# A change to a kernel

A Trainium2 kernel in raw Bass. Each change is traced through the code before it is run; then its result is given, and at the end why.

## The inputs

From the reference program:

~~~python
kernel_name = 'mk_vit_tower_cls_d1_tok_img512_r4_f68a9a'
~~~

The reference program's inputs, by name, type and shape:

~~~text
x: float32 [8, 32, 32, 29]
cls_tok: float32 [1, 1, 128]
L0_tok_W: float32 [29, 128]
L0_attn_qkv_w: float32 [384, 128]
L0_attn_qkv_b: float32 [384]
L0_attn_out_w: float32 [128, 128]
L0_attn_out_b: float32 [128]
L0_ffn_ln1_g: float32 [128]
L0_ffn_ln1_b: float32 [128]
L0_ffn_wq: float32 [128, 128]
L0_ffn_wk: float32 [128, 128]
L0_ffn_wv: float32 [128, 128]
L0_ffn_wo: float32 [128, 128]
L0_ffn_ln2_g: float32 [128]
L0_ffn_ln2_b: float32 [128]
L0_ffn_wr: float32 [128, 64]
L0_ffn_w1: float32 [64, 128, 512]
L0_ffn_b1: float32 [64, 512]
L0_ffn_w2: float32 [64, 512, 128]
L0_ffn_b2: float32 [64, 128]
~~~

## The kernel

This version passes the check below. Parts that the changes do not touch are left out, as marked.

~~~python
from contextlib import ExitStack
import numpy as np
import concourse.bass as bass
from concourse import mybir
ALU = mybir.AluOpType
ACT = mybir.ActivationFunctionType
AX_X = mybir.AxisListType.X
F32 = mybir.dt.float32
F32R = mybir.dt.float32r
BF16 = mybir.dt.bfloat16
I32 = mybir.dt.int32
U32 = mybir.dt.uint32
P = 128
D = 128
H = 8
C = D // H
B = 8
S = 1024
NC = S // P
NT = NC + 1
F_IN = 29
E = 64
F = 512
FC = F // P
TOPK = 2
CAP = 2 * (B * (S + 1) * TOPK // E)
SLOTS = E * CAP
SC = CAP // P
EPS = 1e-5
SCALE = 1.0 / C ** 0.5
def later(n):
    return not (isinstance(n, int) and n == 0)
OUT_OF_BOUNDS = float(1 << 20)
# ... lines 34 to 41 stand in the diff
STEP = {
    "tv7": 2, "ct0": 3, "ct1": 4, "oc": 5, "o0": 6, "o1": 7,
    "stat0a": 7, "stat0b": 8, "stat0c": 9,
    "e0": 14, "e1": 15, "stat1a": 16, "stat1b": 17, "stat1c": 18,
    "n1": 22, "n2": 22, "n3": 22, "n4": 23, "n5": 23, "n6": 24, "n7": 24, "n8": 25, "n0": 26,
    "nt0": 24, "nt1": 26, "q0": 28, "k0": 29, "q1": 31, "k1": 32, "ntc": 34, "qc": 36, "ck": 38,
    "cc": 39, "vc": 47, "v0": 48, "v1": 50,
    "cq0": 52, "cmaxa": 52, "cq1": 53, "cmaxb": 53, "cexp": 55, "pt": 60, "co": 61, "cf": 63,
# ... lines 50 to 52 left out
EARLY = {
    "n1": 13, "n2": 14, "n3": 15, "n4": 16, "n5": 17, "n6": 18, "n7": 20, "n8": 21, "n0": 22,
    "nt0": 18, "q0": 20, "k0": 22, "nt1": 23, "q1": 26, "k1": 29, "ntc": 30, "qc": 31, "ck": 34, "cc": 36,
}
def step(name, k):
    return EARLY.get(name, STEP[name]) if k in (1, 2) else STEP[name]
FINISH = ("tv7", "ct0", "ct1", "oc", "o0", "o1")
EMBED = ("e0", "e1")
PREPARE = ("nt0", "q0", "k0", "nt1", "q1", "k1", "ntc", "qc", "ck", "cc", "vc", "v0", "v1",
           "cq0", "cq1", "pt", "co", "cf")
ROUTE = ("xa", "xb", "xc", "lga", "lgb", "posa", "posb")
def turns(k, prev, nxt):
# ... lines 65 to 73 left out
    order.sort(key=lambda o: (o[0], o[1], rank.get(o[2], 0)))
# ... lines 75 to 87 left out
        before = sum(len(c) for c in CYCLE)
# ... lines 89 to 101 left out
def build(nc, x, cls_tok, pe, tokW, wq1, wk1, wv1, bq1, bk1, bv1, wo1, bo1,
# ... lines 103 to 105 left out
    with ctx:
# ... lines 107 to 112 left out
        slots_in = nc.dram_tensor("slots_in", [SLOTS, ROW], F32).ap()
# ... lines 114 to 119 left out
        ones_bf = sb("ones_bf", [P, P], BF16)
# ... lines 121 to 141 left out
        zero = sb("zero", [P, SC * ROW])
        xT = sb("xT", [F_IN, S])
        hb = sb("hb", [P, 2, NT, D])
        G = sb("G", [P, 2, NT, D])
# ... lines 146 to 153 left out
        qst = sb("qst", [P, H // 2, S], F32R)
        kst = sb("kst", [P, H // 2, S], F32R)
# ... lines 156 to 180 left out
        x2w = sb("x2w", [P, NT, ROW])
        x2 = x2w[:, :, 0:D]
        x2z = sb("x2z", [P, NT, ROW])
# ... lines 184 to 187 left out
        e1 = sb("e1", [P, TOPK, NT])
        oh = sb("oh", [P, TOPK, NT, E])
# ... lines 190 to 192 left out
        pk = sb("pk", [P, TOPK, NT])
        keep = sb("keep", [P, TOPK, NT])
        rt = sb("rt", [P, 12, NT])
        sidx = sb("sidx", [P, NT, TOPK], U32)
# ... lines 197 to 206 left out
        yout = [hb[:, 0, 0:4, :], hb[:, 1, 0:4, :]]
        three = NT * D
        flat = [t[:, :, :].rearrange("p c d -> p (c d)") for t in (N, nT, ctxT)]
        flat += [hb[:, i].rearrange("p c d -> p (c d)") for i in range(2)]
# ... lines 211 to 216 left out
        gain = [flat[2 * b:2 * b + 2] for b in range(B)]
        keepers = [t[:, :, :].rearrange("p a s -> p (a s)")[:, three * i:three * (i + 1)].bitcast(F32)
                   for t in (qst, kst) for i in range(3)]
        keepers += [G[:, i].rearrange("p c d -> p (c d)") for i in range(2)]
        vtick = sb("vtick", [P, 1])
        consts = sb("consts", [P, 5, NT])
        tick = sb("tick", [P, 1])
# ... lines 224 to 227 left out
        ps = psum("ps", [P, 6, 512])
        psV = psum("psV", [P, 512])
        psX = psum("psX", [P, 512])
        x4 = psX[:, :].rearrange("p (c d) -> p c d", d=D)
        xcol = psX[:, 0:1]
        xhc = psX[:, 0:NC * H]
        xrow = psX[0:1, 0:D]
        xm = psX[0:NC, 0:P]
        xav = psX[:, 0:2 * P]
        names = """const clear minus cls init zeroed attended x
            xfull xfree stk0 stk1 stk2 stk3 mrow0 mrow1 p1 p1u mr p2 exp av avs pd pe ut
            st ln lnlink bothlink biased hi qclink ohr ohp bd cm ce cmk ctx x2 gd ge tok rlink consts ohs runlink oh scat sidx gated rden x2g pcs normg normn x2f res resd0 resd1
            wa0 wa1 wb0 wb1 bb0 bb1 xi0 xi1 tp xt xh wh ws hp gl yp yo yst0 yst1 done
            lp la lc lx lvar lpow lsm lohs lz lacc tick mc mk blank kept yl0 yl1 yl2 yl3 yl4 yl5 yl6 yl7 both whole out""".split()
        s = {n: sem("s_" + n) for n in names}
        LN_LINKS, BOTH_LINKS, QC_LINKS, R_LINKS, RUN_LINKS = 6, 9, 7, 10, 10
        CONSTS = 27
        Z_LINKS = 25
        STK = 16 * (12 + 2)
        U_HEAD = 2 * NC
        T_ATT = H * NC
        CLEAR = TOPK * TOT // CAP // (2 * B - 4)
        UNITS = 2 * T_ATT
        TAKEN_0 = 1024
        LP = {n: i + 1 for i, n in enumerate(("tv", "oc", "ct0", "ct1", "o0", "o1", "xa", "xc", "lga", "lgc", "xb",
                                              "lgb", "posa", "posb"))}
        def bank_free(u):
            before = u - 3 if u >= 3 else max(v for v in range(UNITS) if v % 3 == u) - UNITS
            return before + 1
        def slots(eng, slot):
            slot(Slot(0, 0, prev=False))
            with eng.Fori(0, B // 2 - 1) as r:
# ... lines 260 to 262 left out
            for k in (1, 2, 3):
                slot(Slot(B // 2 - 1, k, nxt=k < 3, done=True))
        def chain(eng, name, links, count):
            seen = [0]
            def link(ins):
# ... lines 268 to 270 left out
                eng.wait_ge(s[name], links * count + seen[0])
# ... lines 272 to 274 left out
        def _(sp):
            loads = [(ident[:, :], ident_d), (headmask[:, :], headmask_d), (headmaskT[:, :], headmaskT_d),
# ... lines 277 to 280 left out
                     (bo[:, :], bo1.broadcast_to([P, D])), (g1[:, :], ln1g), (c1[:, :], ln1b),
                     (g2[:, :], ln2g.broadcast_to([P, D])), (c2[:, :], ln2b.broadcast_to([P, D])),
                     (wrt[:, :], wr), (lower[:, :], lower_d), (b1t[:, :, :], b1), (token[:, :], token_d)]
            assert len(loads) == CONSTS
            for dst, src in loads:
                sp.dma_start(dst, src).then_inc(s["const"], 16)
            sp.wait_ge(s["clear"], 1)
            sp.dma_start(clst[0:1, :], cls_tok).then_inc(s["cls"], 16)
            sp.dma_start(xT[:, :], x[:, 0:S]).then_inc(s["x"], 16)
            sp.wait_ge(s["init"], 3)
            for h in range(H):
                p0 = HALF * (h % 2) + GRP
                sp.dma_start(kst[p0:p0 + 1, h // 2, :].bitcast(F32), mT[:, 0, :].bitcast(F32)).then_inc(s["minus"], 16)
            def load_tokens(b):
                sp.dma_start(xT[:, :], x[:, bass.ds(b * S, S)]).then_inc(s["x"], 16)
            def stack(p, z=None):
                for p0 in (GRP, HALF + GRP):
                    sp.dma_start(qst[p0:p0 + 1, p, :].bitcast(F32), zrow[:, :]).then_inc(s["stk%d" % p], 16)
                if z is not None:
                    sp.wait_ge(s["xfree"], z.turn("k1") + 1)
# ... lines 301 to 312 left out
            def sp_slot(z):
                if z.nxt and z.k in (3, 0):
                    load_tokens(2 * (z.pair + 1) if z.k == 3 else 2 * z.pair + 1)
                if z.prev:
                    sp.wait_ge(s["p2"], UNITS * z.n)
# ... lines 318 to 320 left out
                if z.prev and z.k in (3, 0) and z.nxt:
                    b = 2 * z.pair if z.k == 3 else 2 * z.pair - 1
                    sp.wait_ge(s["res"], b + 1)
                    sp.dma_start(stream[bass.ds(b * NT * P, NT * P), :].rearrange("(c p) d -> p c d", p=P),
                                 G[:, (z.k + 1) % 2, :, :]).then_inc(s["resd%d" % ((z.k + 1) % 2)], 16)
                sp.wait_ge(s["xfree"], z.turn("tm5") + 1)
                maxima_rows(4)
                if z.nxt:
                    for p in range(2):
                        sp.wait_ge(s["p2"], UNITS * z.n + 4 * NC * (p + 1))
# ... lines 331 to 333 left out
                if z.nxt:
                    sp.wait_ge(s["p2"], UNITS * z.n + 12 * NC)
# ... lines 336 to 343 left out
            sp.wait_ge(s["xfree"], z.turn("k1") + 1)
# ... lines 345 to 351 left out
            for i in range(2):
                sp.wait_ge(s["resd%d" % i], 16 * (B // 2 - 1))
            sp.wait_ge(s["p2"], UNITS * 2 * B)
            for b in range(B - 2):
                sp.dma_start(keepers[b].rearrange("p (c d) -> p c d", d=D),
                             stream[b * TOK:(b + 1) * TOK, :].rearrange("(c p) d -> p c d", p=P)
                             ).then_inc(s["kept"], 16)
            def load_up(e, i):
                sp.wait_ge(s["ws"], e + 1)
                sp.dma_start(w1t[i], w1[bass.ds(e * D, D), :]).then_inc(s["wa%d" % i], 16)
# ... lines 362 to 364 left out
            sp.wait_ge(s["scat"], 16 * B * NT * TOPK)
            def load_slots(e, i):
                sp.wait_ge(s["tp"], e + 1)
                sp.wait_ge(s["mc"], e + 1)
                sp.dma_start(xflat[i], slots_in[bass.ds(e * CAP, CAP), :].rearrange("(p c) d -> p (c d)", p=P)
                             ).then_inc(s["xi%d" % i], 16)
            def load_down(e, i):
                sp.wait_ge(s["yp"], e + 1)
                sp.wait_ge(s["yo"], e + 1)
                sp.dma_start(w2t[i], w2[bass.ds(e * P, P), :].rearrange("p (f d) -> p f d", d=D)).then_inc(
                    s["wb%d" % i], 16)
                sp.dma_start(b2t[i], b2[bass.ds(e, 1), :].broadcast_to([P, D])).then_inc(s["bb%d" % i], 16)
# ... lines 377 to 387 left out
            for b in range(B):
                for k in range(TOPK):
# ... lines 390 to 392 left out
            for b in range(B):
                sp.wait_ge(s["whole"], b + 1)
                rows = gain[b][0].rearrange("p (c d) -> p c d", d=D)
                sp.dma_start(out[b, 1:S + 1, :].rearrange("(c p) d -> p c d", p=P), rows[:, 1:NT, :]
                             ).then_inc(s["out"], 16)
                sp.dma_start(out[b, 0:1, :], rows[0:1, 0, :]).then_inc(s["out"], 16)
# ... lines 399 to 410 stand in the diff
                u = U_HEAD * h + 2 * c + i
                if u >= 3 or later(n):
                    pe_.wait_ge(s["p1u"], UNITS * n + (TAKEN_0 + bank_free(u)))
# ... lines 414 to 419 stand in the diff
                pe_.transpose(xm, mr[:, h, :].bitcast(F32), ident[:, :]).then_inc(s["xfull"], 1)
            def scores(n, h, c, i):
                u = U_HEAD * h + 2 * c + i
                if c == 0 and i == 0 and h % 2 == 0:
                    for r in range(2):
                        pe_.wait_ge(s["mrow%d" % r], 16 * (n * (H // 2) + h // 2 + 1))
                if u >= 3 or later(n):
                    pe_.wait_ge(s["exp"], UNITS * n + bank_free(u))
                half = slice(HALF * (h % 2), HALF * (h % 2) + HALF)
                pe_.matmul(ps[:, u % 3, :], kst[half, h // 2, c * P:(c + 1) * P],
                           qst[half, h // 2, 512 * i:512 * i + 512], start=True, stop=True).then_inc(s["p2"], 1)
            def values(n, w, h, c):
                t = NC * h + c
                pe_.wait_ge(s["exp"], UNITS * n + 2 * t + 2)
# ... lines 434 to 444 left out
            def prepare(z, name):
# ... lines 446 to 448 left out
                if name in ("e0", "e1"):
# ... lines 450 to 455 left out
                elif name in ("nt0", "nt1"):
# ... lines 457 to 460 left out
                elif name == "ntc":
                    pe_.wait_ge(s["normn"], NT * j + NT)
                    mm = pe_.transpose(psX[:, 0:P], N[:, 0, :], ident[:, :])
                elif name == "qc":
                    pe_.matmul(psX[:, 0:1], wq[:, a, :], nT[:, 0, 0:1], start=True, stop=True)
                    mm = pe_.matmul(psX[:, 1:2], wk[:, a, :], nT[:, 0, 0:1], start=True, stop=True)
                elif name in ("q0", "q1", "k0", "k1"):
# ... lines 468 to 524 left out
            def route(z, name):
# ... lines 526 to 539 left out
                elif name in ("posa", "posb"):
                    if name == "posa":
                        pe_.wait_ge(s["oh"], b + 1)
                    for i, c in enumerate(range(1, NT) if name == "posa" else (0,)):
                        o = psX[:, i * E:(i + 1) * E]
                        pe_.matmul(o, lower[:, :], ohs[:, c, :], start=True, stop=False)
                        mm = pe_.matmul(o, ones_bf[:, :], run[:, c, :], start=False, stop=True)
                mm.then_inc(s["xfull"], 1)
            def pe_slot(z):
                n = z.n
                w = z.k % 2
                for h in range(H):
                    for c in range(NC):
                        t = NC * h + c
                        for i in range(2):
                            if h + 3 < H:
# ... lines 556 to 561 stand in the diff
                        elif h >= 1:
                            values(n, w, h - 1, NC + c - LAG)
                        elif z.prev:
                            values(z.n - 1, 1 - w, H - 1, NC + c - LAG)
                        if c == 1 and h + 2 < H:
                            turn_maxima(z, n, h + 2, "tm%d" % (h + 2))
# ... lines 568 to 574 left out
                            if z.prev and t == step(name, z.k):
                                finish(z, name)
                        for name in EMBED + PREPARE:
                            if name in z.names and t == step(name, z.k):
                                prepare(z, name)
                        for name in ROUTE:
# ... lines 581 to 588 stand in the diff
                    for i in range(2):
                        maxima(0, h, c, i)
                if h < 2:
                    turn_maxima(z, 0, h, "tm%d" % h)
            slots(pe_, pe_slot)
            z = Outside(2 * B)
            for c in range(NC - LAG, NC):
                values(z.n - 1, 1, H - 1, c)
            last = 2 * B
            pe_.wait_ge(s["xfree"], z.base)
            pe_.wait_ge(s["p1u"], UNITS * last + TAKEN_0)
            pe_.wait_ge(s["avs"], last * H)
            for i in range(2):
# ... lines 602 to 607 stand in the diff
                    mm = pe_.transpose(ps[:, 1 + i, c * P:(c + 1) * P],
                                       U[:, 1, 4 * i + c, :, :].rearrange("p h c -> p (h c)"), ident[:, :])
                mm.then_inc(s["lp"], 1)
            for i in range(2):
                pe_.wait_ge(s["lc" if i else "la"], 1)
                for c in range(4):
                    mm = pe_.matmul(ps[:, 4 + i, c * P:(c + 1) * P], ctxT[:, 1 + 4 * i + c, :], wo[:, 1, :],
                                    start=True, stop=True)
                mm.then_inc(s["lp"], 1)
            def tokens_to_columns(chunks, bank):
                for i, c in enumerate(chunks):
                    mm = pe_.transpose(ps[:, bank, i * P:(i + 1) * P], xz[:, c, :], ident[:, :])
                mm.then_inc(s["lp"], 1)
            def logits(chunks, bank):
# ... lines 622 to 627 stand in the diff
            pe_.wait_ge(s["la"], 2)
# ... lines 629 to 638 stand in the diff
            rest = ps[:, 5, :].rearrange("p (c e) -> p c e", e=E)
            pe_.matmul(rest, ones_bf[:, :], before.broadcast_to([P, NC, E]), start=True, stop=False)
            for c in range(NC):
                pe_.matmul(rest[:, c:, :], ones_bf[:, :], ohs[:, c:c + 1, :].broadcast_to([P, NC - c, E]),
                           start=False, stop=False)
            for c in range(NC):
                mm = pe_.matmul(rest[:, c, :], lower[:, :], ohs[:, c + 1, :], start=False, stop=(c == NC - 1))
            mm.then_inc(s["lp"], 1)
# ... lines 647 to 652 stand in the diff
            def turn_slots(e, g, i):
                pe_.wait_ge(s["xi%d" % i], 16 * g + 16)
                pe_.wait_ge(s["xt"], e + 1)
                for c in range(SC):
                    mm = pe_.transpose(psX[:, c * P:(c + 1) * P], xin[i][:, c, 0:D], ident[:, :])
                mm.then_inc(s["tp"], 1)
            def up(e, g, i):
                pe_.wait_ge(s["xt"], e + 2)
                pe_.wait_ge(s["ws"], e + 3)
                for f in range(FC):
                    pe_.wait_ge(s["gl"], FC * e + f + 1)
                    pe_.matmul(ps[:, f, :], w1h[i][:, f:F:FC], xh[i], start=True, stop=False)
                    pe_.matmul(ps[:, f, :], w1l[i][:, f:F:FC], xh[i], start=False, stop=False)
                    pe_.matmul(ps[:, f, :], w1h[i][:, f:F:FC], xl[i], start=False, stop=True).then_inc(s["hp"], 1)
            def down(e, g, i):
# ... lines 668 to 670 left out
                for c in range(SC):
                    for f in range(FC):
                        mm = pe_.matmul(ps[:, 4 + i, c * P:(c + 1) * P], hid[i][:, f, c * P:(c + 1) * P],
# ... lines 674 to 689 left out
        def _(act):
            act.wait_ge(s["const"], 16 * CONSTS)
# ... lines 692 to 702 left out
            def prepare(z, name):
# ... lines 704 to 729 left out
                elif name in ("q0", "q1", "k0", "k1"):
# ... lines 731 to 735 left out
                    act.activation(dst[:, 512 * i:512 * i + 512], psX[:, :], ACT.Identity,
                                   bias=bias[:, 0:1] if a == 0 else 0.0).then_inc(s["hi"], 1)
# ... lines 738 to 770 left out
            def act_slot(z):
                n = z.n
                for h in range(H):
                    for c in range(NC):
                        t = NC * h + c
                        for i in range(2):
                            act.wait_ge(s["p2"], UNITS * n + 2 * t + i + 1)
# ... lines 778 to 811 left out
            act.wait_ge(s["lp"], LP["ct0"])
            act.activation(ctxT[:, 1:5, :].rearrange("p c s -> p (c s)"), ps[:, 1, :], ACT.Copy).then_inc(s["la"], 1)
            act.wait_ge(s["lp"], LP["xa"])
            act.activation(ctxT[:, 1:5, :].rearrange("p c s -> p (c s)"), ps[:, 0, :], ACT.Copy).then_inc(s["la"], 1)
            act.wait_ge(s["lp"], LP["xc"])
            act.activation(ctxT[:, 0, :], ps[:, 3, 0:P], ACT.Copy).then_inc(s["la"], 1)
            act.wait_ge(s["lp"], LP["xb"])
            act.activation(ctxT[:, 5:9, :].rearrange("p c s -> p (c s)"), ps[:, 1, :], ACT.Copy).then_inc(s["la"], 1)
            act.wait_ge(s["gd"], B)
            act.activation(rt[:, 1, :], rt[:, 0, :], ACT.Exp).then_inc(s["ge"], 1)
            act.sem_inc(s["gl"], FC)
            with act.Fori(0, E // 2) as g:
                for i in range(2):
                    e = 2 * g + i
                    act.wait_ge(s["yp"], e + 1)
                    for f in range(FC):
                        act.wait_ge(s["hp"], FC * (e + 2) + f + 1)
                        act.activation(hid[i][:, f, :], ps[:, f, :],
                                       ACT.Gelu_apprx_tanh, bias=b1t[:, f, bass.ds(e, 1)]).then_inc(s["gl"], 1)
        @block.vector
        def _(dve):
            dve.sem_inc(s["p1u"], TAKEN_0)
            dve.memset(zero[:, :], 0.0)
            dve.memset(clst[:, :], 0.0).then_inc(s["clear"], 1)
# ... lines 836 to 838 left out
            dve.memset(vt[:, :, :, :, :], 0.0).then_inc(s["clear"], 1)
            dve.wait_ge(s["clear"], 2)
# ... lines 841 to 847 left out
            dve.memset(mT[:, :, :].bitcast(F32), -1.0).then_inc(s["init"], 1)
            dve.wait_ge(s["const"], 16 * CONSTS)
            dve.wait_ge(s["cls"], 16)
            def maxima(n, w, h, c, i):
                u = U_HEAD * h + 2 * c + i
                dve.wait_ge(s["p1"], UNITS * n + u + 1)
                dve.tensor_reduce(mxu[:, w, h, c, i:i + 1], ps[:, 3 + u % 3, :], AX_X, ALU.max).then_inc(s["p1u"], 1)
            def row_maxima(n, w, h):
                dve.wait_ge(s["p1u"], UNITS * n + (TAKEN_0 + U_HEAD * (h + 1)))
# ... lines 857 to 874 left out
            def statistics(src, count, part, both=False):
                if part == 0 and later(count):
                    dve.wait_ge(s["ln"], count)
                for c in range(3 * part, 3 * part + 3):
                    ins = dve.bn_stats(st[:, c, :], src[:, c, :])
                if part == 2:
                    ins.then_inc(s["st"], 2 if both else 1)
            def prepare(z, name, link):
                j = z.n + 1
                a, w = (z.k + 1) % 4 // 2, (z.k + 1) % 2
                if name.startswith("stat1"):
                    part = "abc".index(name[5])
                    if part == 0:
                        dve.wait_ge(s["xfree"], z.turn("e1") + 1)
                    statistics(hb[:, w], 0 if z.start else 2 * z.n + 1, part)
                    return
                if name == "cmaxa":
                    dve.wait_ge(s["xfree"], z.turn("cq0") + 1)
                    dve.tensor_reduce(csc[:, 1:2], pc[:, 0:512], AX_X, ALU.max)
                    return
                if name == "cmaxb":
                    dve.wait_ge(s["xfree"], z.turn("cq1") + 1)
# ... lines 897 to 902 left out
                if name in ("e0", "e1"):
                    i = int(name[1])
                    if i == 0:
                        if later(z.pair) or z.k == 3:
                            dve.wait_ge(s["res"], 2 * z.pair + 1 if z.k == 3 else 2 * z.pair)
# ... lines 908 to 920 left out
                elif name in ("q0", "q1", "k0", "k1"):
                    i = int(name[1])
                    cs = slice(512 * i, 512 * i + 512)
                    hi, lo, bias = (qh, ql, bq) if name[0] == "q" else (kh, kl, bk)
                    dve.wait_ge(s["hi"], 4 * j + (1 if name[0] == "q" else 2) + 2 * i)
                    dve.scalar_tensor_tensor(lo[:, cs], psX[:, :], bias[:, 0:1] if a == 0 else 0.0,
                                             hi[:, cs].bitcast(F32), ALU.add, ALU.subtract).then_inc(s["xfree"], 1)
# ... lines 928 to 940 left out
                elif name == "co":
                    dve.tensor_tensor(cm[:, :], psX[:, 0:D], headmaskT[:, :], ALU.mult).then_inc(s["xfree"], 1)
                    dve.sem_inc(s["cmk"], 1)
# ... lines 944 to 962 left out
            def route(z, name, link):
# ... lines 964 to 1004 left out
                elif name == "routb":
# ... lines 1006 to 1008 left out
                    ins.then_inc(s["sidx"], 1)
# ... lines 1010 to 1012 left out
                elif name == "routc":
# ... lines 1014 to 1016 left out
                    dve.wait_ge(s["sidx"], b + 1)
# ... lines 1018 to 1088 left out
            dve.wait_ge(s["lp"], LP["tv"])
# ... lines 1090 to 1095 left out
            dve.wait_ge(s["lp"], LP["oc"])
            dve.wait_ge(s["normg"], B)
            dve.tensor_tensor(row[0:1, 0, :], ps[0:1, 3, 0:D], row[0:1, 0, :], ALU.add).then_inc(s["lacc"], 1)
            dve.wait_ge(s["lp"], LP["ct1"])
            dve.tensor_copy(ctxT[:, 5:9, :].rearrange("p c s -> p (c s)"), ps[:, 2, :]).then_inc(s["lc"], 1)
            dve.wait_ge(s["ln"], 2 * z.n - 1)
            dve.wait_ge(s["normn"], NT * z.n)
            dve.wait_ge(s["lacc"], 1)
            dve.bn_stats(st[:, 0, :], row[:, 0, :])
            for i in range(2):
                dve.wait_ge(s["lp"], LP["o%d" % i])
                cs = slice(1 + 4 * i, 5 + 4 * i)
                dve.tensor_tensor(row[:, cs, :], columns[i], row[:, cs, :], ALU.add).then_inc(s["lacc"], 1)
                dve.wait_ge(s["lacc"], 2 + i)
# ... lines 1110 to 1119 left out
            dve.tensor_tensor(v[0], v[5], v[7], ALU.add).then_inc(s["lvar"], 1)
            dve.wait_ge(s["lpow"], 1)
            dve.tensor_tensor(v[3], v[6], v[4], ALU.mult).then_inc(s["lsm"], 1)
            dve.wait_ge(s["lsm"], 1)
            def scaled(lo, hi):
# ... lines 1125 to 1131 left out
                dve.tensor_tensor(xz[:, lo:hi, :], xz[:, lo:hi, :], c2[:, :].unsqueeze(1).broadcast_to(wide),
                                  ALU.add).then_inc(s["lx"], 1)
            scaled(0, 5)
            scaled(5, NT)
            dve.wait_ge(s["ohp"], B - 1)
            lgs = [ps[:, 4, 0:E]] + [ps[:, 2, i * E:(i + 1) * E] for i in range(4)]
            lgs += [ps[:, 3, i * E:(i + 1) * E] for i in range(4)]
            dve.tensor_copy(vtick[:, :], ones_f[:, :])
            for some, name in ((range(0, 5), "lgc"), (range(5, NT), "lgb")):
                dve.wait_ge(s["lp"], LP[name])
                for c in some:
                    ins = dve.max(mv[:, c, :], lgs[c])
                link(ins)
                for c in some:
# ... lines 1146 to 1148 left out
            for k in range(TOPK):
                ins = dve.scalar_tensor_tensor(e1[:, k, :], mi[:, :, k], 1.0, valid[:, :], ALU.add, ALU.mult)
            link(ins)
            for k in range(TOPK):
                ins = dve.tensor_tensor(oh[:, k, :, :], iota1[:, :].unsqueeze(1).broadcast_to([P, NT, E]),
                                        e1[:, k, :].unsqueeze(2).broadcast_to([P, NT, E]), ALU.is_equal)
            link(ins)
            dve.tensor_tensor(ohs[:, :, :], oh[:, 0, :, :], oh[:, 1, :, :], ALU.add).then_inc(s["lohs"], 1)
            dve.wait_ge(s["tok"], B)
            dve.tensor_copy(x2z[:, :, D], token[:, :])
            dve.tensor_copy(x2z[:, :, D + 3], e1[:, 0, :])
            dve.wait_ge(s["ge"], B)
# ... lines 1161 to 1163 left out
            for k in range(TOPK):
                ins = dve.scalar_tensor_tensor(rt[:, 6 + k, :], e1[:, k, :], float(CAP), valid[:, :], ALU.mult,
                                               ALU.mult)
            dve.wait_ge(s["lp"], LP["posb"])
            for k in range(TOPK):
                dve.tensor_tensor(oh[:, k, 1:, :], ps[:, 5, :].rearrange("p (c e) -> p c e", e=E), oh[:, k, 1:, :],
                                  ALU.mult)
                ins = dve.tensor_tensor(oh[:, k, 0, :], ps[:, 1, 0:E], oh[:, k, 0, :], ALU.mult)
            link(ins)
            link(dve.tensor_reduce(pk[:, :, :], oh[:, :, :, :], AX_X, ALU.add))
            link(dve.tensor_scalar(keep[:, :, :], pk[:, :, :], float(CAP), None, ALU.is_lt))
            for k in range(TOPK):
# ... lines 1176 to 1178 left out
            for k in range(TOPK):
                ins = dve.tensor_scalar(rt[:, 6 + k, :], rt[:, 8 + k, :], -OUT_OF_BOUNDS, OUT_OF_BOUNDS - CAP,
                                        ALU.mult, ALU.add)
            link(ins)
            dve.wait_ge(s["x2f"], B)
            for k in range(TOPK):
                dve.tensor_tensor(x2z[:, :, D + 1 + k], rt[:, 3 + k, :], keep[:, k, :], ALU.mult)
                ins = dve.tensor_tensor(sidx[:, :, k], rt[:, 10 + k, :], rt[:, 6 + k, :], ALU.add)
# ... lines 1187 to 1192 stand in the diff
            dve.sem_inc(s["xt"], 1)
            dve.sem_inc(s["ws"], 2)
            dve.sem_inc(s["mc"], 2)
            def take_slots(e, g, i):
                dve.wait_ge(s["tp"], e + 3)
# ... lines 1198 to 1205 left out
            def keep_meta(e, i):
                dve.tensor_copy(meta[:, i, :, :], xin[i][:, :, D:ROW]).then_inc(s["mc"], 1)
            def take_down(e, g, i):
                dve.wait_ge(s["mc"], e + 3)
                if later(g):
                    dve.wait_ge(s["yst%d" % i], 16 * SC * g)
                row, g0, g1, first = (meta[:, i, :, j] for j in range(4))
                this = iota1[:, bass.ds(e, 1)]
                dve.tensor_scalar(part[:, 0, :], first, this, float(TOT), ALU.not_equal, ALU.mult)
                dve.scalar_tensor_tensor(part[:, 1, :], first, this, g0, ALU.is_equal, ALU.mult)
                dve.scalar_tensor_tensor(part[:, 2, :], first, this, g1, ALU.not_equal, ALU.mult
                                         ).then_inc(s["mk"], 1)
                dve.wait_ge(s["mk"], 2 * e + 1)
# ... lines 1219 to 1222 left out
                dve.tensor_tensor(yout[i], ps[:, 4 + i, :].rearrange("p (c d) -> p c d", d=D),
                                  b2t[i].unsqueeze(1).broadcast_to([P, SC, D]), ALU.add).then_inc(s["mk"], 1)
                dve.wait_ge(s["mk"], 2 * e + 2)
                dve.tensor_tensor(yout[i], yout[i], og[:, i, :].unsqueeze(2).broadcast_to([P, SC, D]),
                                  ALU.mult).then_inc(s["yo"], 1)
            for i in range(2):
                take_slots(i, 0, i)
                keep_meta(i, i)
            def pair(g):
                for i in range(2):
# ... lines 1233 to 1239 stand in the diff
            for i in range(2):
                take_down(E - 2 + i, E // 2 - 1, i)
            dve.wait_ge(s["kept"], 16 * (B - 2))
            dve.wait_ge(s["res"], B)
            for b in range(B):
                dve.wait_ge(s["yl%d" % b], 16 * TOPK)
                dve.tensor_tensor(gain[b][0], gain[b][0], gain[b][1], ALU.add).then_inc(s["both"], 1)
                dve.wait_ge(s["both"], b + 1)
                dve.tensor_tensor(gain[b][0], gain[b][0], keepers[b], ALU.add).then_inc(s["whole"], 1)
        @block.gpsimd
        def _(pool):
            pool.memset(kst[:, :, :].bitcast(F32), 0.0).then_inc(s["init"], 1)
            pool.memset(qst[:, :, :].bitcast(F32), 0.0).then_inc(s["init"], 1)
            pool.memset(tick[:, :], 0.0).then_inc(s["tick"], 1)
            pool.wait_ge(s["tick"], 1)
            pool.sem_inc(s["x2f"], 1)
            last_slot = pool.to_reg(SLOTS - 1)
            last_share = pool.to_reg(TOPK * TOT - 1)
            pool.sem_inc(s["tok"], 1)
# ... lines 1259 to 1261 left out
            pool.wait_ge(s["clear"], 1)
            pool.wait_ge(s["const"], 16 * CONSTS)
            def norm(count, src=None, dst=None, add=None):
                link = chain(pool, "lnlink", LN_LINKS, count)
                pool.wait_ge(s["st"], count + 1)
# ... lines 1267 to 1274 left out
                if dst is not None:
                    link(pool.tensor_tensor(dst, src, v[6].unsqueeze(2).broadcast_to([P, NT, D]), ALU.subtract))
                    pool.tensor_tensor(src, src, add, ALU.add).then_inc(s["res"], 1)
# ... lines 1278 to 1285 left out
                pool.tensor_tensor(dst, dst, v[4].unsqueeze(2).broadcast_to([P, NT, D]), ALU.mult
                                   ).then_inc(s["ln"], 1)
            def norm_both(z):
# ... lines 1289 to 1307 left out
                link(pool.tensor_tensor(G[:, w], hb[:, w], v[6].unsqueeze(2).broadcast_to([P, NT, D]), ALU.subtract))
                pool.tensor_tensor(G[:, w], G[:, w], v[5].unsqueeze(2).broadcast_to([P, NT, D]), ALU.mult
                                   ).then_inc(s["normg"], 1)
                pool.sem_inc(s["lnlink"], 2 * LN_LINKS)
            def norm_next(z):
                a, w = (z.k + 1) % 4 // 2, (z.k + 1) % 2
                count = 0 if z.start else 2 * z.n + 1
                norm(count)
                if a == 0:
                    pool.wait_ge(s["normn"], NT * (z.n + 1) + NT)
                    pool.tensor_tensor(hb[:, w], hb[:, w], bo[:, :].unsqueeze(1).broadcast_to([P, NT, D]),
                                       ALU.add).then_inc(s["biased"], 1)
            def norm_last(z):
                w = (z.k - 1) % 2
                norm(2 * z.n, G[:, w], x2[:, :, :], hb[:, w])
            def expert_input(z):
                b = 2 * z.pair if z.k == 3 else 2 * z.pair - 1
                pool.wait_ge(s["ln"], 2 * z.n + 1)
                pool.tensor_tensor(x2[:, :, :], x2[:, :, :], g2[:, :].unsqueeze(1).broadcast_to([P, NT, D]),
                                   ALU.mult).then_inc(s["x2g"], 1)
                pool.wait_ge(s["x2g"], b + 1)
                pool.tensor_tensor(x2[:, :, :], x2[:, :, :], c2[:, :].unsqueeze(1).broadcast_to([P, NT, D]),
                                   ALU.add).then_inc(s["x2"], 1)
            def class_share(n, w, h):
                pool.wait_ge(s["pe"], n * H + h + 1)
                pool.tensor_tensor(Ut[:, :, h, 0:C], vcb[:, w, C * h:C * h + C].unsqueeze(1).broadcast_to([P, NC, C]),
                                   Ut[:, :, h, C:C + 1].broadcast_to([P, NC, C]), ALU.mult).then_inc(s["ut"], 1)
            def running(b):
# ... lines 1336 to 1339 left out
                link(pool.tensor_tensor(run[:, 0, :], run[:, NT, :], ones_bf[:, 0:E], ALU.mult))
                for c in range(NT):
                    link(pool.tensor_tensor(run[:, c + 1, :], run[:, c, :], ohs[:, c, :], ALU.add))
                pool.sem_inc(s["oh"], 1)
            def ranks(b, turn):
                pool.wait_ge(s["xfree"], turn + 1)
# ... lines 1346 to 1374 stand in the diff
                for h in range(H):
                    if h + 2 < H:
                        class_share(n, w, h + 2)
# ... lines 1378 to 1385 stand in the diff
                                       zero[:, 0:SC * D]).then_inc(s["blank"], 16)
                    if h == 0 and z.k in (1, 2):
                        norm_both(z)
                    if h == 0 and z.prev and z.k in (3, 0):
                        norm_last(z)
# ... lines 1391 to 1397 left out
                if not z.prev:
                    pool.wait_ge(s["zeroed"], 16 * E)
                if z.prev and z.k in (3, 0):
                    if z.nxt:
                        scatter(2 * z.pair if z.k == 3 else 2 * z.pair - 1)
                    else:
                        scatter(B - 2, some=range(5), last=False)
# ... lines 1405 to 1421 stand in the diff
                pool.tensor_tensor(tick[:, :], tick[:, :], tick[:, :], ALU.mult).then_inc(s["tick"], 1)
                for c in range(SC):
                    pool.indirect_dma_start(
                        out=shares, out_offset=bass.IndirectOffsetOnAxis(ap=oidx[:, i, c:c + 1], axis=0),
                        in_=yout[i][:, c, :], in_offset=None, bounds_check=last_share,
                        oob_is_err=False).then_inc(s["yst%d" % i], 16)
            pool.wait_ge(s["blank"], 16 * TOPK * TOT // CAP)
# ... lines 1429 to 1439 left out
def kernel(**inputs):
# ... lines 1441 to 1450 left out
    arrays = {
        "x": i["x"].reshape(B * S, F_IN).T,
# ... lines 1453 to 1467 left out
        "headmask_d": np.repeat(np.eye(H, dtype=np.float32), C, axis=0),
        "headmaskT_d": np.tile(np.repeat(np.eye(32, H, dtype=np.float32), C, axis=1), (4, 1)),
# ... lines 1470 to 1485 left out
~~~

## The check

Each version is built for the chip and then run in the instruction-level simulator with its race detector on. The run must end, and the outputs must be finite and agree with the reference within bounds. A version can fail by a data race, a semaphore race, a deadlock, NaN or inf, wrong values, a read of memory that it has not written, or a refusal by the build. The simulator fills memory that was never written with NaN and refuses most reads of bytes that still belong to an earlier tile.

## Change 1, to the kernel above

~~~diff
--- before.py
+++ after.py
@@ -34,8 +34,8 @@
 HALF = 64
 GRP = 3 * C
 LAG = 2
-CLS_ROWS = 16
-CLEARED_0, CLEARED_1 = 6, 26
+WARM = {"start": 40, "e0": 2, "e1": 40, "nt0": 2, "nt1": 2, "q0": 4, "k0": 4, "q1": 4, "k1": 4, "ntc": 1, "qc": 4,
+        "vc": 1, "v0": 2, "v1": 2, "cq0": 2, "cq1": 18, "pt": 1, "co": 1}
 ROW = D + 4
 TOK = NT * P
 TOT = B * TOK
@@ -399,12 +399,14 @@
             sp.wait_ge(s["out"], 32 * B)
         @block.tensor
         def _(pe_):
-            pe_.wait_ge(s["const"], 16 * CONSTS)
-            pe_.wait_ge(s["init"], 3)
             def turn(z, name):
                 v = z.turn(name)
                 if later(v):
                     pe_.wait_ge(s["xfree"], v)
+            def warm(count, bank):
+                for _ in range(count):
+                    pe_.matmul(bank, ones_bf[:, :], ones_bf[:, :].unsqueeze(1).broadcast_to([P, 4, P]), start=True,
+                               stop=True)
             def maxima(n, h, c, i):
                 if h % 2 == 0 and c == 0 and i == 0:
                     pe_.wait_ge(s["stk%d" % (h // 2)], STK * (n + 1))
@@ -414,6 +416,13 @@
                 half = slice(HALF * (h % 2), HALF * (h % 2) + HALF)
                 pe_.matmul(ps[:, 3 + u % 3, :], qst[half, h // 2, c * P:(c + 1) * P],
                            kst[half, h // 2, 512 * i:512 * i + 512], start=True, stop=True).then_inc(s["p1"], 1)
+            def fill(n, h, c, i):
+                u = U_HEAD * (h + 3) + 2 * c + i
+                if u < UNITS + 3:
+                    pe_.wait_ge(s["p1u"], UNITS * n + (TAKEN_0 + u - 2))
+                half = slice(HALF * ((h + 3) % 2), HALF * ((h + 3) % 2) + HALF)
+                pe_.matmul(ps[:, 3 + u % 3, :], qst[half, 0, c * P:(c + 1) * P],
+                           kst[half, 0, 512 * i:512 * i + 512], start=True, stop=True)
             def turn_maxima(z, n, h, name):
                 turn(z, name)
                 pe_.wait_ge(s["mr"], n * H + h + 1)
@@ -556,6 +565,8 @@
                                 maxima(n, h + 3, c, i)
                             elif z.nxt:
                                 maxima(z.n + 1, h + 3 - H, c, i)
+                            else:
+                                fill(n, h, c, i)
                             scores(n, h, c, i)
                         if c >= LAG:
                             values(n, w, h, c - LAG)
@@ -581,8 +592,13 @@
                             if name in z.names and t == step(name, z.k):
                                 route(z, name)
             z = Outside(-1)
+            pe_.wait_ge(s["clear"], 2)
+            warm(WARM["start"], ps[:, 0, :])
+            pe_.wait_ge(s["const"], 16 * CONSTS)
+            pe_.wait_ge(s["init"], 3)
             for name in EMBED + PREPARE:
                 prepare(z, name)
+                warm(WARM.get(name, 0), ps[:, 0, :])
             pe_.wait_ge(s["minus"], 16 * H)
             for h in range(3):
                 for c in range(NC):
@@ -602,6 +618,7 @@
                 mm = pe_.transpose(ps[:, 0, i * P:(i + 1) * P], avs[:, 1, i * P:(i + 1) * P], ident[:, :])
             mm.then_inc(s["lp"], 1)
             pe_.matmul(ps[0:1, 3, 0:D], clc[:, 1:2], wo[:, 1, :], start=True, stop=True).then_inc(s["lp"], 1)
+            warm(3, psX[:, :])
             pe_.wait_ge(s["ctx"], last * H)
             for i in range(2):
                 for c in range(4):
@@ -622,6 +639,7 @@
                 for i, c in enumerate(chunks):
                     mm = pe_.matmul(ps[:, bank, i * E:(i + 1) * E], ctxT[:, c, :], wrt[:, :], start=True, stop=True)
                 mm.then_inc(s["lp"], 1)
+            warm(28, psX[:, :])
             pe_.wait_ge(s["lx"], 1)
             tokens_to_columns(range(1, 5), 0)
             tokens_to_columns((0,), 3)
@@ -629,10 +647,12 @@
             logits(range(1, 5), 2)
             pe_.wait_ge(s["la"], 3)
             logits((0,), 4)
+            warm(3, psX[:, :])
             pe_.wait_ge(s["lx"], 2)
             tokens_to_columns(range(5, NT), 1)
             pe_.wait_ge(s["la"], 4)
             logits(range(5, NT), 3)
+            warm(20, psX[:, :])
             pe_.wait_ge(s["oh"], B - 1)
             pe_.wait_ge(s["lohs"], 1)
             before = run[:, NT:NT + 1, :]
@@ -647,6 +667,8 @@
             pe_.matmul(ps[:, 1, 0:E], lower[:, :], ohs[:, 0, :], start=True, stop=False)
             pe_.matmul(ps[:, 1, 0:E], ones_bf[:, :], run[:, NT, :], start=False, stop=True).then_inc(s["lp"], 1)
             pe_.wait_ge(s["attended"], 1)
+            pe_.wait_ge(s["scat"], 16 * (B * NT * TOPK - 3))
+            warm(24, psX[:, :])
             pe_.sem_inc(s["hp"], 2 * FC)
             pe_.sem_inc(s["tp"], 2)
             pe_.sem_inc(s["yp"], 2)
@@ -1187,6 +1209,7 @@
             ins.then_inc(s["sidx"], 1)
             dve.wait_ge(s["sidx"], B)
             dve.sem_inc(s["gated"], 1)
+            dve.wait_ge(s["res"], B)
             dve.wait_ge(s["gated"], B)
             dve.sem_inc(s["attended"], 1)
             dve.sem_inc(s["yo"], 2)
@@ -1233,7 +1256,6 @@
                     take_slots(2 * g + i, g, i)
                     take_down(2 * g + (i - 2), g - 1, i)
                     keep_meta(2 * g + i, i)
-            dve.wait_ge(s["res"], B)
             pair(1)
             with dve.Fori(2, E // 2) as g:
                 pair(g)
@@ -1346,29 +1368,21 @@
                 for k in range(TOPK):
                     ins = pool.tensor_tensor(oh[:, k, :, :], oh[:, k, :, :], pos[:, :, :], ALU.mult)
                 ins.then_inc(s["ohp"], 1)
-            def scatter(b, rows=x2w, some=range(NT), first=True, last=True, residual=False):
+            def scatter(b, rows=x2w, some=range(NT), first=True, last=True):
                 if first:
                     pool.wait_ge(s["sidx"], b + 1)
                     pool.wait_ge(s["gated"], b + 1)
                     pool.wait_ge(s["tick"], b + 1)
                     pool.tensor_tensor(tick[:, :], tick[:, :], tick[:, :], ALU.mult).then_inc(s["tick"], 1)
                 for c in some:
-                    rows_of = slice(0, P if c else CLS_ROWS)
                     for k in range(TOPK):
                         pool.indirect_dma_start(
-                            out=slots_in, out_offset=bass.IndirectOffsetOnAxis(ap=sidx[rows_of, c, k:k + 1], axis=0),
-                            in_=rows[rows_of, c, :], in_offset=None, bounds_check=last_slot,
+                            out=slots_in, out_offset=bass.IndirectOffsetOnAxis(ap=sidx[:, c, k:k + 1], axis=0),
+                            in_=rows[:, c, :], in_offset=None, bounds_check=last_slot,
                             oob_is_err=False).then_inc(s["scat"], 16)
-                if residual:
-                    pool.wait_ge(s["lx"], 2)
-                    pool.tensor_tensor(G[:, 1], G[:, 1], hb[:, 1], ALU.add).then_inc(s["res"], 1)
                 if last:
                     pool.wait_ge(s["scat"], 16 * NT * TOPK * b + 16 * NT * TOPK)
                     pool.sem_inc(s["x2f"], 1)
-            def clear_slots(lo, hi):
-                for e in range(lo, hi):
-                    pool.dma_start(slots_in[e * CAP:(e + 1) * CAP, :].rearrange("(p c) d -> p (c d)", p=P),
-                                   zero[:, :]).then_inc(s["zeroed"], 16)
             def pool_slot(z):
                 n = z.n
                 w = z.k % 2
@@ -1378,8 +1392,9 @@
                     elif z.nxt:
                         class_share(z.n + 1, 1 - w, h + 2 - H)
                     if not z.prev:
-                        rest = E - CLEARED_0 - CLEARED_1
-                        clear_slots(E - rest + h * rest // H, E - rest + (h + 1) * rest // H)
+                        for e in range(h * E // H, (h + 1) * E // H):
+                            pool.dma_start(slots_in[e * CAP:(e + 1) * CAP, :].rearrange("(p c) d -> p (c d)", p=P),
+                                           zero[:, :]).then_inc(s["zeroed"], 16)
                     if z.prev and z.nxt and 2 <= h < 2 + CLEAR and not z.done:
                         at = (CLEAR * (z.n - 1) + h - 2) * CAP
                         pool.dma_start(shares[bass.ds(at, CAP), :].rearrange("(p c) d -> p (c d)", p=P),
@@ -1405,17 +1420,16 @@
                     if z.k == 0:
                         for i in range(2):
                             pool.wait_ge(s["resd%d" % i], 16 * z.pair)
-            pool.wait_ge(s["x"], 16)
-            clear_slots(0, CLEARED_0)
             norm_next(Outside(-1))
-            clear_slots(CLEARED_0, CLEARED_0 + CLEARED_1)
             for h in range(2):
                 class_share(0, 0, h)
             slots(pool, pool_slot)
             pool.wait_ge(s["lvar"], 1)
             pool.tensor_tensor(sm[:, 4, :], sm[:, 0, :], consts[:, 0, :], ALU.pow).then_inc(s["lpow"], 1)
             scatter(B - 2, some=range(5, NT), first=False)
-            scatter(B - 1, x2z, residual=True)
+            pool.wait_ge(s["lx"], 2)
+            pool.tensor_tensor(G[:, 1], G[:, 1], hb[:, 1], ALU.add).then_inc(s["res"], 1)
+            scatter(B - 1, x2z)
             def send(e, i):
                 pool.wait_ge(s["yo"], e + 3)
                 pool.wait_ge(s["tick"], e + (B + 1))
~~~

### Trace

1. The hunks, in order.
 - The constants drop `CLS_ROWS` and `CLEARED_*` and add the `WARM` counts.
 - The PE opening moves the `const`/`init` waits and adds `warm`, which reads `ones_bf` and writes a bank given as an argument.
 - `fill` is new: it reads `qst`/`kst` pair 0 and writes banks 3..5 of `ps`.
 - `pe_slot` calls `fill` when neither branch of maxima applies.
 - The prologue gains `warm` into `ps[:, 0, :]` behind `clear` 2.
 - The tail gains `warm` into `psX` at five places, the last behind a new wait on `scat`.
 - The vector tail moves `dve.wait_ge(s["res"], B)` ahead of `attended`.
 - `scatter` uses all 128 rows in chunk 0 and loses `residual`; `clear_slots` goes.
 - `pool_slot` clears all 64 blocks; the early clears and the `x` wait go; the residual add moves before `scatter(B - 1, x2z)`.

2. `fill`, counts. U_HEAD = 16, UNITS = 128, and `fill` runs for h = 5, 6, 7 of the slot with `nxt` false (n = 15).
 - First trip: h = 5, c = 0, i = 0 gives u = 128, bank 3 + 2. The last maxima unit on that bank is 125, whose reduction brings `p1u` to base + 126; the wait is u - 2 = 126.
 - u = 129 needs unit 126, count 127; u = 130 needs unit 127, count 128. Both match.
 - From u = 131 to 175 there is no wait. Could a reader remain? All 128 reductions of n = 15 are covered by then, and `fill` does not increment `p1`, so no reduction follows. Closed by `if u < UNITS + 3`.

3. `fill`, operands. Does a DMA into `keepers` (aliases of `qst`/`kst`) overwrite what it reads? SP waits `sp.wait_ge(s["p2"], UNITS * 2 * B)` = 2048. Each `fill` stands before `scores` of the same (h, c, i), and the last scores increment brings `p2` to 2048. The Trainium skill states that matmuls start and complete in program order, so the last fill is finished too. The printed `stack` row DMAs for pairs 0 and 1 are under `if z.nxt`, so none runs in the last slot. Closed.

4. Later use of banks 3..5. The tail writes `ps[0:1, 3, 0:D]`, then `ps[:, 4 + i, ...]`, all from PE, and the vector engine reads them only after `lp`. PE writes land in issue order, so the leftovers are overwritten with `start=True`. Closed.

5. `warm` at the start. `ones_bf` is [P, P] bf16. The moving operand is [P, 4, P], 512 columns, and the output is one bank of 512 fp32, within the one-bank limit. The output is 2-D while the moving operand is 3-D with a step of 0; the element counts agree, and the skill sets no rank rule. Who writes `ones_bf`? The writer stands in omitted lines, perhaps 836-838 before the `vt` memset that brings `clear` to 2, perhaps later. This stays open in the printed text and carries no verdict.

6. `ps[:, 0, :]` in the prologue. Does anyone read bank 0 there? The printed prologue work uses `psX`, and the maxima use banks 3..5. The first score, u = 0 at n = 0, also writes bank 0, from PE with `start=True` and `p2` following it. The exponential waits on `p2`. Closed by engine order.

7. `psX` in the tail. Are all earlier readers done before `warm(3, psX[:, :])`? `pe_.wait_ge(s["xfree"], z.base)` with `Outside(2 * B)` precedes it, and `xfree` counts the takers of that bank. The printed tail reads of logits and ranks use `ps`, not `psX`. The next user is `turn_slots`, also PE. Closed.

8. Moved `res` wait: can a cycle form? The vector engine now waits `res` >= 8 before `attended`. Pool reaches the eighth `res` after `lvar`, the rest of `scatter(B - 2)` (`first=False`, so no `gated` wait) including its own DMA wait, and `lx` >= 2. `lvar` and `lx` are incremented by the vector engine earlier. Pool needs `sidx` and `gated` of B only in `scatter(B - 1)`; `sidx` has been issued and the last `gated` increment comes before the moved wait. No cycle.

9. Clearing. Per head h: `range(h * E // H, (h + 1) * E // H)`: h = 0 gives 0..7, h = 4 gives 32..39, h = 7 gives 56..63. That is 64 DMAs, matching `pool.wait_ge(s["zeroed"], 16 * E)`. `zero` is memset before `clst`, whose increment Pool waits for with `clear` >= 1. Closed.

10. Chunk 0 with 128 rows. Are rows 16..127 written, and sent nowhere? For the last image `sidx[:, :, k]` and `x2z[:, :, D]` are written on all partitions. Rows 1..15 were already scattered although the class chunk has one token, so the `valid` factor must already push non-tokens past `bounds_check=last_slot`; the full-height `valid[:, :]` does the same for the others. Lines 1176-1178 are omitted, but nothing printed is cut at 16. The count stays 18 per image. No fault visible.

11. The new wait: `pe_.wait_ge(s["scat"], 16 * (B * NT * TOPK - 3))`. The threshold is 16 * (8*9*2 - 3) = 16 * 141 = 2256; the full total is 2304. Which increments meet it? After image 6 Pool waits for 16*18*6 + 288 = 2016, so that part is settled. Image 7 then issues 18 indirect DMAs, each `.then_inc(s["scat"], 16)`, with no wait between them. The PE wait asks for 240 of their 288, a sum that 15 of the 18 can supply.

12. Does queue order fix which 15? The Trainium skill's DMA page says nothing orders DMAs across the 16 engines, that completion on one issuing engine is not FIFO, and that two DMAs in flight sharing a semaphore let a later one's early engine completions fill an earlier one's count. So the wait can be met by partial increments of DMAs 16, 17 and 18 in place of parts of earlier ones. It is a wait which different increments can meet.

13. Do the other printed DMA waits look alike? `const`, `zeroed`, `minus`, `kept`, `blank`, SP's `scat` and Pool's own `scat` wait ask for everything issued so far. `stk0..3`, `mrow0/1`, `resd0/1`, `yl0..7` are split so that each wait takes a whole group. The new wait is the only printed one inside an in-flight group. It guards no data, since `warm` writes an idle bank and SP still waits for 2304, so values would stay right; the order of increments is what is at fault.

14. Does it hang? The scatters do not wait for PE's later `tp`, `hp`, `yp`, and `attended` comes from the vector engine; 2256 is reached. No deadlock.

15. Weighing. Banks, aliases, clearing counts and the moved waits close. Step 5 depends on omitted lines. The fault that follows from printed lines is the threshold 2256 within 18 unordered DMA completions, present on every schedule as an ambiguous wait. The forecast is a semaphore race at PE's `scat` wait; if the detector takes one queue's completions as ordered, the version would pass.

Verdict before the run: it fails with a semaphore race (chance of passing: 36 in 100).

### Result

The version failed with a data race.

~~~text
PsumBankConflict: PSUM bank conflict (core 0): PE WRITE(ps) and the earlier PE WRITE(ps) both use PSUM bank 3, partitions 0-31, and nothing orders them: the earlier instruction is PE instruction #10083 and engine PE is only synchronized with PE instructions through #10082. PSUM collision: two Tensor Engine matmuls from different row tiles (stationary operands at SBUF partitions 0 and 64, tiling mode 64x128) write the same PSUM bank quadrant (partitions 0-127 and 0-127) without ordering. The PE array runs different row tiles of one tiling mode concurrently; on trn2 this is NRT error 1004 (PSUM_COLLISION) at 4 or more fp32 columns per matmul and silently wrong sums at 1-2 columns.
Prior Instruction I-11872 :  PE Matmult out=[dt.float32@ps_set+1536:[[3072, 128], [1, 512]]] in=[dt.float32r@kst_set+512:[[4096, 64], [1, 512]], dt.float32r@qst_set+768:[[4096, 64], [1, 128]]] start_tensor_calc=True stop_tensor_calc=True tile_size=(64, 128) tile_position=(0, 0) 
Current Instruction I-11893 :  PE Matmult out=[dt.float32@ps_set+1536:[[3072, 128], [1, 512]]] in=[dt.float32r@kst_set+262144:[[4096, 64], [1, 512]], dt.float32r@qst_set+262144:[[4096, 64], [1, 128]]] start_tensor_calc=True stop_tensor_calc=True tile_size=(64, 128) tile_position=(64, 0) 
~~~

## Trying a fix

Both writes come from `fill`. The prior one, with `qst` offset 768 and `kst` offset 512 on tile (0, 0), is h = 5, c = 6, i = 1: u = 141, bank 3 + 141 % 3 = 3. The current one, at offset 262144 = 64 * 4096 on tile (64, 0), is h = 6, c = 0, i = 0: u = 144, again bank 3. The change's `(h + 3) % 2` switches the row tile at each head, while `if u < UNITS + 3` ends the waits at u = 130. Queue order does not separate row tiles in one bank. A repair can be an ordering, one row tile or another bank. The operands are arbitrary, so the lower half serves every `fill`; the first three already wait for the reductions of `maxima`. `scores` and `maxima` switch behind waits. Separately, steps 11 and 12 rightly fault the partial `scat` wait: increments of the last three DMAs are unordered against it, so it takes the full total.

~~~diff
--- before.py
+++ after.py
@@ -421,5 +421,5 @@
                 if u < UNITS + 3:
                     pe_.wait_ge(s["p1u"], UNITS * n + (TAKEN_0 + u - 2))
-                half = slice(HALF * ((h + 3) % 2), HALF * ((h + 3) % 2) + HALF)
+                half = slice(0, HALF)
                 pe_.matmul(ps[:, 3 + u % 3, :], qst[half, 0, c * P:(c + 1) * P],
                            kst[half, 0, 512 * i:512 * i + 512], start=True, stop=True)
@@ -668,5 +668,5 @@
             pe_.matmul(ps[:, 1, 0:E], ones_bf[:, :], run[:, NT, :], start=False, stop=True).then_inc(s["lp"], 1)
             pe_.wait_ge(s["attended"], 1)
-            pe_.wait_ge(s["scat"], 16 * (B * NT * TOPK - 3))
+            pe_.wait_ge(s["scat"], 16 * B * NT * TOPK)
             warm(24, psX[:, :])
             pe_.sem_inc(s["hp"], 2 * FC)
~~~

Every `fill` now uses tile (0, 0), so units 141 and 144 share a row tile and queue order suffices; the crossing from `maxima` stays behind `p1u`. The full `scat` count of 2304 is reached without PE, as SP already relies on it, so no deadlock follows. No count or space changes. The remaining risk is a second fault in the tail that the early stop hid, such as a left-out reader of `psX` or an unordered use of `ones_bf`. Chance of passing: 75 in 100.

The patched version passed the check.

The pass confirms that `fill` with `half = slice(0, HALF)` leaves no bank conflict that the check reports; the patched version was not run on a chip. This cures the fault and gives up only alternating halves. A semaphore on `fill` was another place.

The `scat` hunk was not tested alone, so it is not proven. It gives up `warm(24, psX[:, :])` beside the last scatters. "No count or space changes" is false: that threshold rises from 2256 to 2304. "Reached without PE" is too wide: the last scatters need earlier PE work, such as the `lp` count of `posb`, but nothing that PE issues after the `scat` wait.

## Why change 1 failed

The Trainium skill's PSUM page gives the deciding rule: TensorE writes from different row tiles must not meet in one bank at once, and software has to synchronize them. Before the change, `maxima` waited on `p1u`, whose increment follows the reduction of the bank's previous unit, so each change of row tile came behind a finished write.

The page measures error 1004 for overlapping writes. Several matmuls separate the reported pair, so whether they overlap on a chip is unclear (not run).

The trace in hindsight. Step 2 went wrong. It asked only "Could a reader remain?" and closed u = 131 to 175 by `if u < UNITS + 3`, never asking about the earlier writer. Step 4 applied "PE writes land in issue order" to the tail's later writes, which the message does not fault; it did not compare two `fill` writes in different row tiles, for which issue order is not enough. `half = slice(HALF * ((h + 3) % 2), HALF * ((h + 3) % 2) + HALF)` shows the row tile changing with h while the bank repeats every three units, so the conflict could be worked out before the run. Step 15 repeated the error when it counted the banks as closed, so the forecast named a semaphore race where the run reported a data race.

Steps 11 to 13 hold on the `scat` wait for 2256: the increments left uncounted are ordered neither after the wait nor after the counted ones. No run shows it being flagged, since the failing run stopped at the bank conflict and the patched version no longer has that threshold.

To carry over. When matmuls are added that reuse a PSUM bank, check each against the earlier PE writes to the same bank and partition quadrant: if the operand's start partition puts it in another row tile of the same tiling mode and nothing, such as a wait or an explicit drain, already orders the two, keep to one row tile, use another bank or add a completion wait or an explicit drain, even when nothing reads the result.
